# A change to a kernel

A Trainium2 kernel in raw Bass. Each change is traced through the code before it is run; then its result is given, and at the end why.

## The inputs

The reference program's inputs, by name, type and shape:

~~~text
L0_attn_x: float32 [2, 1024, 512]
L0_attn_Wu: float32 [512, 512]
L0_attn_bu: float32 [512]
L0_attn_Wv: float32 [512, 512]
L0_attn_bv: float32 [512]
L0_attn_Wg1: float32 [128, 512]
L0_attn_bg1: float32 [128]
L0_attn_Wg2: float32 [512, 128]
L0_attn_bg2: float32 [512]
L0_attn_conv_w: float32 [512, 1, 3]
L0_attn_conv_b: float32 [512]
L0_ffn_gate_weight: float32 [8, 512]
L0_ffn_wi: float32 [8, 512, 2048]
L0_ffn_wo: float32 [8, 2048, 512]
~~~

## The kernel

This version passes the check below. Parts that the changes do not touch are left out, as marked.

~~~python
from contextlib import ExitStack
import concourse.bass as bass
from concourse import mybir
ALU = mybir.AluOpType
ACT = mybir.ActivationFunctionType
F32 = mybir.dt.float32
F32R = mybir.dt.float32r
BF16 = mybir.dt.bfloat16
I32 = mybir.dt.int32
AX_X = mybir.AxisListType.X
P = 128
BATCH, SEQ, D = 2, 1024, 512
T = BATCH * SEQ
TILES = T // P
DC = D // P
E, INTER = 8, 2048
CAP = 320
SLOTS = E * CAP
PARTS = [(0, 128), (128, 128), (256, 64)]
WIDTHS = range(240, CAP + 1, 16)
GROUP = 4
GROUPS = TILES // GROUP
# ... lines 23 to 28 stand in the diff
DH = D // 4
ROW = D + 4
W_COL, STD_COL, MEAN_COL, TOKEN_COL = range(D, ROW)
EPS = 1e-5
KB = 1024
GATE0, BU0, BV0, BG20, CB0, BG10, CW0, SMALL = 0, 32, 36, 40, 44, 48, 49, 64
def build_kernel(nc, x, wuT, wvT, wg1T, wg2T, small_in, wi, wo, out):
    x_tiles = x.rearrange("b (n p) d -> p (b n) d", p=P)
    out_tiles = out[0:T, :].rearrange("(n p) d -> p n d", p=P)
    disp = nc.dram_tensor("disp", [SLOTS + T, ROW], F32, kind="Internal").ap()
    x1 = nc.dram_tensor("x1", [T + SLOTS, D], F32, kind="Internal").ap()
    with ExitStack() as ctx:
        base = (nc.sbuf_base + 31) // 32 * 32
        top = [base]
        def at(name, shape, dt, offset):
            return nc.alloc_sbuf_tensor_at(name, shape, dt, offset=offset)
        def size(shape, dt):
            n = 2 if dt is BF16 else 4
            for s in shape[1:]:
# ... lines 48 to 54 left out
        xt = put("xt", [P, TILES, D], F32)
        a_xn = top[0]
        xn = put("xn", [P, TILES, ROW], F32)
        wu = [put(f"wu{k}", [P, DC, D], F32R) for k in "hl"]
        wv = [put(f"wv{k}", [P, DC, D], F32R) for k in "hl"]
        wg1 = [put(f"wg1{k}", [P, DC, DH], F32R) for k in "hl"]
        wg2 = [put(f"wg2{k}", [P, D], F32R) for k in "hl"]
        ident = put("ident", [P, P], F32)
        tri = put("tri", [P, P], BF16)
        ones = put("ones", [P, P], BF16)
# ... lines 65 to 75 left out
        taken = put("taken", [P, E + 1], I32)
        slot_rows = put("slot_rows", [P, SLOTS // P], F32)
        res_row = put("res_row", [P, len(PARTS)], I32)
        slot_w = put("slot_w", [P, len(PARTS)], F32)
# ... lines 80 to 87 left out
        woh = put("woh", [P, 2, ICS, D], F32R)
        wol = put("wol", [P, 2, ICS, D], F32R)
        a_gel = top[0]
        gel = put("gel", [P, 2, ICS, CAP], F32)
        hth = put("hth", [P, 2, ICS, CAP], F32R)
        htl = put("htl", [P, 2, ICS, CAP], F32R)
        dth = put("dth", [P, DC, CAP], F32R)
        dtl = put("dtl", [P, DC, CAP], F32R)
        dtok = put("dtok", [P, len(PARTS), ROW], F32)
        eoT = put("eoT", [P, DC, CAP], F32)
# ... lines 98 to 100 left out
        xr = at("xr", [P, len(PARTS), D], F32, a_xn)
        eotok = at("eotok", [P, len(PARTS), D], F32, a_xn + size(xr.shape, F32))
        raw_u = [at(f"raw_u{k}", [P, DC, D], F32, a_xt + 8 * KB * k) for k in range(2)]
        raw_g1 = at("raw_g1", [P, DC, DH], F32, a_xt + 16 * KB)
        raw_g2 = at("raw_g2", [P, D], F32, a_xt + 18 * KB)
# ... lines 106 to 129 left out
        before = put("before", [P, GROUPS + 1, E], BF16)
        so_far = put("so_far", [P, E], F32)
        assert max(top[0], ffn_top) <= nc.sbuf_usable_end, (top[0], ffn_top, nc.sbuf_usable_end)
        acc = [ctx.enter_context(nc.psum_tensor(f"acc{k}", [P, 512], F32)) for k in range(4)]
        psH = [ctx.enter_context(nc.psum_tensor(f"psH{k}", [P, 512], F32)) for k in range(2)]
        psT = [ctx.enter_context(nc.psum_tensor(f"psT{k}", [P, 512], F32)) for k in range(2)]
        ps_logitT = [acc[k][0:E, :] for k in (0, 1)]
        ps_logit = [acc[k][:, 0:GROUP * E] for k in (0, 1)]
        ps_rank = [acc[k][:, 0:GROUP * E] for k in (2, 3)]
        def sem(name):
            return ctx.enter_context(nc.semaphore(name))
        class Layer:
            def __init__(self, n):
# ... lines 143 to 151 left out
                self.lgT_copied = sem(f"lgT_copied{n}")
                self.lg_turned = sem(f"lg_turned{n}")
                self.lg_copied = sem(f"lg_copied{n}")
                self.diff_done = sem(f"diff_done{n}")
                self.exp_done = sem(f"exp_done{n}")
                self.oh_done = sem(f"oh_done{n}")
                self.before_done = sem(f"before_done{n}")
                self.rank_done = sem(f"rank_done{n}")
                self.rank_used = sem(f"rank_used{n}")
                self.taken_done = sem(f"taken_done{n}")
                self.rows_done = sem(f"rows_done{n}")
                self.scattered = sem(f"scattered{n}")
                self.wi_in = [sem(f"wi_in{n}_{k}") for k in range(2)]
                self.wo_in = [sem(f"wo_in{n}_{k}") for k in range(2)]
                self.wi_hi = sem(f"wi_hi{n}")
                self.wi_lo = sem(f"wi_lo{n}")
                self.wo_hi = sem(f"wo_hi{n}")
                self.wo_lo = sem(f"wo_lo{n}")
                self.h_ready = sem(f"h_ready{n}")
# ... lines 171 to 177 stand in the diff
                self.tokT_done = sem(f"tokT_done{n}")
                self.dt_hi = sem(f"dt_hi{n}")
                self.dt_lo = sem(f"dt_lo{n}")
                self.outT_done = sem(f"outT_done{n}")
                self.rows_set = sem(f"rows_set{n}")
                self.meta = sem(f"meta{n}")
                self.may_send = sem(f"may_send{n}")
                self.xr_done = sem(f"xr_done{n}")
                self.out_dve = sem(f"out_dve{n}")
                self.kept = sem(f"kept{n}")
                self.res_out = sem(f"res_out{n}")
                self.eotok_free = sem(f"eotok_free{n}")
        layers = [Layer(0), Layer(1)]
        x_tile = [sem(f"x_tile{j}") for j in range(GROUP)]
        x_in = [sem(f"x_in{g}") for g in range(1, GROUPS)]
        small_loaded = sem("small_loaded")
        w_raw_in = sem("w_raw_in")
        uv_hi = sem("uv_hi")
        uv_lo = sem("uv_lo")
        g_hi = sem("g_hi")
        g_lo = sem("g_lo")
# ... lines 199 to 209 left out
        n_xT = sem("n_xT")
        n_pad = sem("n_pad")
        n_xTh = sem("n_xTh")
        n_xTl = sem("n_xTl")
        p_ring = sem("p_ring")
        a_h = sem("a_h")
        d_hh = sem("d_hh")
        d_hl = sem("d_hl")
        a_gate = sem("a_gate")
        d_ug = sem("d_ug")
        d_vg = sem("d_vg")
        d_glob = sem("d_glob")
        a_glh = sem("a_glh")
        d_gll = sem("d_gll")
        a_conv = sem("a_conv")
        d_tap = sem("d_tap")
        d_conv = sem("d_conv")
        p_conv = sem("p_conv")
        d_addc = sem("d_addc")
# ... lines 229 to 236 stand in the diff
        def i_u(g, c):
            return i_gate(g, c) + 1
        def i_v(g, c):
            return i_gate(g, c) + (3 if c == DC - 1 and g < GROUPS - 1 else 2)
        def i_h(g):
            return i_u(g - 1, DC - 1) + 1 if g else 0
        def convT(g, c):
            return xn[:, GROUP * g + c, 0:D]
        @block.sync
        def _(sp):
            sp.dma_start(small[:, :], small_in).then_inc(small_loaded, 16)
            for j in range(GROUP):
                sp.dma_start(xt[:, j, :], x_tiles[:, j, :]).then_inc(x_tile[j], 16)
            for g in range(1, GROUPS):
                sp.dma_start(xt[:, g * GROUP:(g + 1) * GROUP, :],
                             x_tiles[:, g * GROUP:(g + 1) * GROUP, :]).then_inc(x_in[g - 1], 16)
            sp.wait_ge(dve_const, 1)
            for k in range(4):
                rows = SLOTS // 4
                sp.dma_start(disp[k * rows:(k + 1) * rows, 0:TOKEN_COL].rearrange("(p r) d -> p r d", p=P),
                             zeros[:, :].rearrange("p (r d) -> p r d", d=TOKEN_COL)).then_inc(zero_out, 16)
            def load_wi(s, e, u, k):
                sp.dma_start(raw_wi[k][:, :, :],
                             wi[bass.ds(e, 1), :, u * UNIT:(u + 1) * UNIT]
                             .rearrange("a (c p) i -> p (a c) i", p=P)).then_inc(s.wi_in[k], 16)
            def load_wo(s, e, u, k):
                sp.dma_start(raw_wo[k][:, :, :],
                             wo[bass.ds(e, 1), u * UNIT:(u + 1) * UNIT, :]
                             .rearrange("a (c p) d -> p (a c) d", p=P)).then_inc(s.wo_in[k], 16)
            def load_tokens(s, e):
                sp.dma_start(dtok[:, 0:2, :], disp[bass.ds(e * CAP, 256), :]
                             .rearrange("(c p) d -> p c d", p=P)).then_inc(s.dtok_in, 16)
                sp.dma_start(dtok[0:64, 2, :], disp[bass.ds(e * CAP + 256, 64), :]).then_inc(s.dtok_in, 16)
            for n, s in enumerate(layers):
# ... lines 271 to 286 left out
                def next_tokens(e, following, s=s):
                    sp.wait_ge(s.tokT_done, DC * e + DC)
                    sp.wait_ge(s.xr_done, 3 * e + 3)
                    sp.wait_ge(s.meta, 4 * e + 4)
                    load_tokens(s, following)
                def ahead(e, k, s=s):
                    if k == 2:
                        next_tokens(e, e + 1)
                    done = e * STEPS + 2 * (k + 1)
# ... lines 296 to 304 left out
                if n == 0:
                    sp.wait_ge(s.xn_done, GROUPS)
                    sp.wait_ge(s.xn_done0, 1)
                    sp.dma_start(raw_u[0][:, :, :], wuT.rearrange("(c p) r -> p c r", p=P)).then_inc(w_raw_in, 16)
                    sp.dma_start(raw_u[1][:, :, :], wvT.rearrange("(c p) r -> p c r", p=P)).then_inc(w_raw_in, 16)
                    sp.dma_start(raw_g1[:, :, :], wg1T.rearrange("(c p) r -> p c r", p=P)).then_inc(w_raw_in, 16)
                    sp.dma_start(raw_g2[:, :], wg2T).then_inc(w_raw_in, 16)
                with sp.Fori(1, E - 1) as e:
# ... lines 313 to 317 left out
                if n == 0:
                    sp.wait_ge(uv_lo, 2 * DC)
                    sp.wait_ge(g_lo, 2)
# ... lines 321 to 329 left out
        def _(pool):
            pool.memset(ident[:, :], 0.0).then_inc(pool_const, 1)
            pool.memset(tri[:, :], 1.0).then_inc(pool_const, 1)
            pool.memset(ones[:, :], 1.0).then_inc(pool_const, 1)
            pool.memset(expo[:, :], -0.5).then_inc(pool_const, 1)
            pool.wait_ge(pool_const, 4)
            pool.affine_select(out=ident[:, :], in_=ident[:, :], compare_op=ALU.not_equal, fill=1.0,
# ... lines 337 to 341 left out
            pool.iota(slot0[:, :, :], [[CAP, E], [0, GROUP]], base=-1, channel_multiplier=0,
# ... lines 343 to 353 left out
            def columns(g, s):
                pool.wait_ge(s.rstd_done, 2 * g + 2)
                q = slice(g * GROUP, (g + 1) * GROUP)
                pool.tensor_tensor(xn[:, q, STD_COL], var[:, q], rstd[:, q], ALU.mult).then_inc(s.cols_done, 1)
                pool.tensor_copy(xn[:, q, MEAN_COL], mv[:, q, 0]).then_inc(s.cols_done, 1)
            def scatter(g, s):
# ... lines 360 to 368 left out
                for t in range(g * GROUP, (g + 1) * GROUP):
                    pool.indirect_dma_start(disp[:, :], bass.IndirectOffsetOnAxis(ap=to_row[:, t:t + 1], axis=0),
# ... lines 371 to 375 left out
            for n, s in enumerate(layers):
                pool.sem_inc(s.eotok_free, 1)
# ... lines 378 to 381 left out
                else:
                    pool.wait_ge(s0.dtok_in, 32 * (E + 1))
# ... lines 384 to 404 left out
                def expert(e, s=s, target=target):
                    pool.wait_ge(s.meta, 4 * e + 4)
                    pool.wait_ge(s.kept, 16 * (UNITS if s is s0 else GROUPS))
                    for i, (k, _) in enumerate(HELD):
                        m = PARTS[k][1]
                        pool.wait_ge(s.out_dve, 3 + 3 * e + i + 1)
                        pool.sem_inc(s.may_send, 1)
                        pool.indirect_dma_start(target[:, :],
                                                bass.IndirectOffsetOnAxis(ap=res_row[0:m, k:k + 1], axis=0),
                                                eotok[0:m, k, :], None).then_inc(s.res_out, 16)
                    pool.wait_ge(s.res_out, 48 * e + 48)
                    pool.sem_inc(s.eotok_free, 1)
                with pool.Fori(0, E) as e:
                    expert(e)
        @block.scalar
        def _(act):
            copy = ACT.Copy
            for n, s in enumerate(layers):
                act.sem_inc(s.gelu_done, ICS)
                act.sem_inc(s.eoT_done, 1)
                def norm(g, rstd_sem, xn_sem, tiles=GROUP):
                    act.wait_ge(rstd_sem, 2 * (g + 1))
                    for t in range(g * GROUP, g * GROUP + tiles):
                        ins = act.activation(xn[:, t, 0:D], xt[:, t, :], ACT.Identity,
                                             bias=shift[:, t:t + 1], scale=rstd[:, t:t + 1])
                    ins.then_inc(xn_sem, 1)
                def copy_tokens(g, s=s):
                    for c in range(DC):
# ... lines 433 to 435 left out
                        act.activation(xTt[:, g % 2, c, :], psT[c % 2][:, :], copy).then_inc(s.xT_copied, 1)
# ... lines 437 to 444 left out
                    if n == 0 or g >= 2:
                        copy_tokens(g)
                    if n == 0 and g + 1 < GROUPS:
                        norm(g + 1, s.rstd_done, s.xn_done)
                    if g >= 2:
                        exps(g - 2)
                exps(GROUPS - 2)
                exps(GROUPS - 1)
                act.preload_act_table(ACT.Gelu)
                def wi_split(e, step, s=s):
                    k = (step // 2) % 2
                    if step % 2 == 0:
                        act.wait_ge(s.wi_in[k], 32 * e + 16 * (step // 4 + 1))
                    act.wait_ge(s.h_ready, ICS * STEPS * e + ICS * (step + 1))
                    act.activation(wih[:, step % 2, :, :],
                                   raw_wi[k][:, :, (step % 2) * HALF:(step % 2 + 1) * HALF],
                                   copy).then_inc(s.wi_hi, 1)
                def wo_split(e, step, s=s):
# ... lines 463 to 516 stand in the diff
                if n == 1:
                    break
                nxt = layers[1]
                def place(g):
                    return 1 + (g % 2) * GT
                def take_xT(g):
                    if g == 2:
                        act.wait_ge(d_tap, 2 * DC)
                    if g == 3:
                        act.wait_ge(d_conv, 2 * DC)
                    if g >= 2:
                        act.wait_ge(p_ring, i_v(g - 2, DC - 1) + 1)
                    for c in range(DC):
                        act.wait_ge(n_T, DC * g + c + 1)
                        act.activation(xT[:, c, place(g):place(g) + GT], psT[c % 2][:, :], copy).then_inc(n_xT, 1)
                        act.wait_ge(n_xT, DC * g + c + 1)
                        act.activation(xTh[g % 2][:, c, :], xT[:, c, place(g):place(g) + GT],
                                       copy).then_inc(n_xTh, 1)
                def conv_mid(g):
                    for c in range(DC):
                        act.activation(convT(g, c), xT[:, c, place(g):place(g) + GT], ACT.Identity,
                                       bias=small[:, CB0 + c:CB0 + c + 1],
                                       scale=small[:, CW0 + 3 * c + 1:CW0 + 3 * c + 2]).then_inc(a_conv, 1)
                def relu(g):
# ... lines 541 to 543 left out
                    act.activation(hid[:, :], acc[i_h(g) % 4][:, :], ACT.Relu,
                                   bias=small[:, BG10:BG10 + 1]).then_inc(a_h, 1)
                def glob_hi(i):
                    g, c = divmod(i, DC)
# ... lines 548 to 550 left out
                    act.activation(glh[:, g % 2, c, :], vg[c % 2][:, :], copy).then_inc(a_glh, 1)
# ... lines 552 to 554 left out
                for g in range(GROUPS):
                    more = g + 1 < GROUPS
                    for c in range(DC):
# ... lines 558 to 561 left out
                        act.activation(gate[:, :], acc[i_gate(g, c) % 4][:, :], ACT.Sigmoid,
                                       bias=small[:, BG20 + c:BG20 + c + 1]).then_inc(a_gate, 1)
# ... lines 564 to 584 left out
        def _(dve):
            seq = [0]
            def then(ins):
                ins.then_inc(dve_seq, 1)
# ... lines 589 to 591 left out
            def lo(out, full, hi):
                return dve.tensor_tensor(out, full, hi.bitcast(F32), ALU.subtract)
# ... lines 594 to 606 left out
            def norm_half(rstd_sem, xn0_sem):
                dve.wait_ge(rstd_sem, 1)
                for t in range(GROUP // 2, GROUP):
                    ins = dve.tensor_scalar(xn[:, t, 0:D], xt[:, t, :], mv[:, t, 0:1], rstd[:, t:t + 1],
                                            ALU.subtract, ALU.mult)
                ins.then_inc(xn0_sem, 1)
# ... lines 613 to 615 left out
            def route(g, s):
# ... lines 617 to 641 left out
                if old:
                    then(dve.reciprocal(t4[:, b, 3, :], t4[:, b, 2, :]))
                    then(dve.tensor_scalar(t4[:, b, 6, :], t4[:, b, 4, :], float(CAP), None, ALU.is_le))
# ... lines 645 to 671 left out
            def all_taken(s):
                dve.wait_ge(s.rank_done, GROUPS + 1)
                dve.tensor_copy(taken[:, 0:E], ps_logit[0][:, 0:E]).then_inc(s.taken_done, 1)
# ... lines 675 to 678 left out
            then(dve.memset(taken[:, E:E + 1], 0))
            then(dve.memset(one_col[:, :], 1.0))
            for n, s in enumerate(layers):
                dve.sem_inc(s.ht_lo, 2)
                dve.sem_inc(s.out_dve, 3)
                if n == 0:
                    start_count(s)
                    moments(0, s.var_done, x_tile)
                    norm_half(s.rstd_done, s.xn_done0)
                    for g in range(1, GROUPS):
                        moments(g, s.var_done, [x_in[g - 1]] * GROUP)
                    dve.wait_ge(pool_const, 10)
                for g in range(n, GROUPS + 1):
                    route(g, s)
                all_taken(s)
                if n == 0:
                    dve.wait_ge(s.taken_done, 1)
                    for bank in (*acc, *psH):
                        then(dve.memset(bank[:, :], 0.0))
                def wi_split(e, step, s=s):
                    k = (step // 2) % 2
                    dve.wait_ge(s.wi_hi, STEPS * e + step + 1)
                    lo(wil[:, step % 2, :, :], raw_wi[k][:, :, (step % 2) * HALF:(step % 2 + 1) * HALF],
                       wih[:, step % 2, :, :]).then_inc(s.wi_lo, 1)
                def wo_split(e, step, s=s):
                    k = (step // 2) % 2
# ... lines 705 to 737 stand in the diff
                                dve.tensor_copy(slot_w[0:m, parts], dtok[0:m, parts, W_COL]).then_inc(s.meta, 1)
# ... lines 739 to 758 stand in the diff
                    expert(e, False)
                expert(E - 1, True)
                if n == 1:
                    break
                nxt = layers[1]
                def place(g):
                    return 1 + (g % 2) * GT
                def xT_lo(g):
                    for c in range(DC):
                        dve.wait_ge(n_xTh, DC * g + c + 1)
                        if c == 0 and g >= 2:
                            dve.wait_ge(p_ring, i_v(g - 2, DC - 1) + 1)
                        lo(xTl[g % 2][:, c, :], xT[:, c, place(g):place(g) + GT],
                           xTh[g % 2][:, c, :]).then_inc(n_xTl, 1)
                def split_h(g):
                    dve.wait_ge(a_h, g + 1)
                    dve.tensor_copy(hh[:, :], hid[:, :]).then_inc(d_hh, 1)
                    dve.wait_ge(d_hh, g + 1)
                    lo(hl[:, :], hid[:, :], hh[:, :]).then_inc(d_hl, 1)
                def glob_lo(i):
                    g, c = divmod(i, DC)
                    dve.wait_ge(a_glh, i + 1)
                    lo(gll[:, g % 2, c, :], vg[c % 2][:, :], glh[:, g % 2, c, :]).then_inc(d_gll, 1)
                def adds(w):
                    dve.wait_ge(p_conv, w + 1)
                    dve.tensor_tensor(xt[:, w, :], psT[w % 2][:, :], xt[:, w, :], ALU.add).then_inc(d_addc, 1)
                    dve.wait_ge(p_uv, w + 1)
                    dve.wait_ge(d_addc, w + 1)
                    dve.tensor_tensor(xt[:, w, :], psH[w % 2][:, :], xt[:, w, :], ALU.add).then_inc(d_addu, 1)
                def chain(g, c):
# ... lines 789 to 793 left out
                    dve.scalar_tensor_tensor(ug[:, :], acc[i_u(g, c) % 4][:, :], small[:, BU0 + c:BU0 + c + 1],
# ... lines 795 to 806 left out
                    dve.scalar_tensor_tensor(vg[c % 2][:, :], acc[i_v(g, c) % 4][:, :],
# ... lines 808 to 841 left out
                        if c == 2:
                            if more:
                                xT_lo(g + 1)
                            if g >= 2:
                                next_moments(g - 2)
                        if c == 3:
                            tap(g, 2)
                glob_lo(DC * GROUPS - 1)
                adds(GROUP * (GROUPS - 1) - 1)
                next_moments(GROUPS - 2)
                start_count(nxt)
                for j in range(GROUP):
                    adds(GROUP * (GROUPS - 1) + j)
                next_moments(GROUPS - 1)
                route(0, nxt)
        @block.tensor
        def _(pe):
            def product(out, lhs, rhs, first, last):
                (lh, ll), (rh, rl) = lhs, rhs
# ... lines 861 to 866 stand in the diff
                if k >= 2:
                    pe.wait_ge(*turned[k - 2])
                turned.append((freed_by, value))
                return psT[k % 2]
            tokens = pe.alloc_register("tokens")
# ... lines 872 to 878 stand in the diff
                        pe.wait_ge(s.xn_done0, 1)
                    for c in range(DC):
                        to = turn_bank(s.xT_copied, DC * g + c + 1)
                        for j in range(GROUP):
                            ins = pe.transpose(to[:, j * P:(j + 1) * P],
                                               xn[:, GROUP * g + j, c * P:(c + 1) * P], ident[:, :])
                        ins.then_inc(s.xT_done, 1)
                def logits(g, s=s):
                    pe.wait_ge(s.xT_copied, DC * g + DC)
                    if g == 0:
                        if s is layers[0]:
                            pe.wait_ge(small_loaded, 16)
                        else:
                            pe.wait_ge(d_vg, DC * GROUPS)
                    if g >= 2:
                        pe.wait_ge(s.lg_copied, g - 1)
                    for c in range(DC):
                        ins = pe.matmul(ps_logitT[g % 2], small[:, GATE0 + c * E:GATE0 + (c + 1) * E],
                                        xTt[:, g % 2, c, :], start=(c == 0), stop=(c == DC - 1))
                    ins.then_inc(s.logits_done, 1)
                def logits_by_tokens(g, s=s):
                    pe.wait_ge(s.lgT_copied, g + 1)
                    for j in range(GROUP):
                        ins = pe.transpose(ps_logit[g % 2][:, j * E:(j + 1) * E], lgT[:, j * P:(j + 1) * P],
                                           ident[0:E, 0:E])
                    ins.then_inc(s.lg_turned, 1)
                def ranks(g, s=s):
# ... lines 906 to 910 left out
                        pe.wait_ge(s.rank_used, g - 1)
                    pe.matmul(out, tri[:, :], ohb[:, a], start=True, stop=False)
                    for k in range(1, GROUP):
                        pe.matmul(out[:, :, k:], ones[:, :], ohb[:, a, :, 0:GROUP - k], start=False, stop=False)
                    pe.matmul(out, ones[:, :], before[:, g, :].unsqueeze(2).to_broadcast(each),
                              start=False, stop=True).then_inc(s.rank_done, 1)
                if n == 0:
                    turn(0)
                for g in range(GROUPS):
                    if n == 0 or g >= 1:
                        logits(g)
                        if g + 1 < GROUPS:
                            turn(g + 1)
                        logits_by_tokens(g)
                    if g >= 1:
                        ranks(g - 1)
                ranks(GROUPS - 1)
                pe.wait_ge(s.before_done, GROUPS + 1)
# ... lines 929 to 995 stand in the diff
                        return
                    half = len(widths) // 2
                    with pe.If_lt(tokens, widths[half - 1] + 1):
                        at_width(e, widths[:half])
# ... lines 1000 to 1009 stand in the diff
                def bank(freed_by, value):
                    u = len(used)
                    if u >= 4:
                        pe.wait_ge(*used[u - 4])
                    used.append((freed_by, value))
                    return acc[u % 4][:, :]
                turned.clear()
                def turn_group(g):
                    pe.wait_ge(n_xn, g + 1)
                    if g == 0:
                        pe.wait_ge(n_xn0, 1)
                    for c in range(DC):
                        to = turn_bank(n_xT, DC * g + c + 1)
                        for j in range(GROUP):
                            ins = pe.transpose(to[:, j * P:(j + 1) * P],
                                               xn[:, GROUP * g + j, c * P:(c + 1) * P], ident[:, :])
                        ins.then_inc(n_T, 1)
                def turn_conv(g, j):
                    if j == 0:
                        pe.wait_ge(d_conv, DC * (g + 1))
                    to = turn_bank(d_addc, GROUP * g + j + 1)
                    for c in range(DC):
                        ins = pe.transpose(to[:, c * P:(c + 1) * P], convT(g, c)[:, j * P:(j + 1) * P],
                                           ident[:, :])
                    ins.then_inc(p_conv, 1)
                def times_wu(g, j):
# ... lines 1036 to 1042 left out
                    for c in range(DC):
                        ins = product(psH[j % 2][:, :], (glh[:, a, c, q], gll[:, a, c, q]),
                                      (wu[0][:, c, :], wu[1][:, c, :]), c == 0, c == DC - 1)
                    ins.then_inc(p_uv, 1)
                def hidden(g):
                    a = g % 2
                    to = bank(a_h, g + 1)
                    for c in range(DC):
                        pe.wait_ge(n_xTl, DC * g + c + 1)
                        ins = product(to, (wg1[0][:, c, :], wg1[1][:, c, :]), (xTh[a][:, c, :], xTl[a][:, c, :]),
                                      c == 0, c == DC - 1)
                    ins.then_inc(p_ring, 1)
                def projection(g, w, c, freed_by):
                    a = g % 2
                    to = bank(freed_by, DC * g + c + 1)
                    r = slice(c * P, (c + 1) * P)
                    for k in range(DC):
                        ins = product(to, (w[0][:, k, r], w[1][:, k, r]), (xTh[a][:, k, :], xTl[a][:, k, :]),
                                      k == 0, k == DC - 1)
                    ins.then_inc(p_ring, 1)
                nxt = layers[1]
                turn_group(0)
                pe.wait_ge(g_lo, 2)
                pe.wait_ge(uv_lo, 2 * DC)
                hidden(0)
                for g in range(GROUPS):
                    more = g + 1 < GROUPS
                    for c in range(DC):
                        if c == 0:
                            pe.wait_ge(d_hl, g + 1)
                        to = bank(a_gate, DC * g + c + 1)
                        r = slice(c * P, (c + 1) * P)
                        product(to, (wg2[0][:, r], wg2[1][:, r]), (hh[:, :], hl[:, :]), True, True).then_inc(p_ring, 1)
                        projection(g, wu, c, d_ug)
                        if c == DC - 1 and more:
                            hidden(g + 1)
                        projection(g, wv, c, d_vg)
# ... lines 1080 to 1094 left out
def kernel(L0_attn_x, L0_attn_Wu, L0_attn_bu, L0_attn_Wv, L0_attn_bv, L0_attn_Wg1, L0_attn_bg1, L0_attn_Wg2,
# ... lines 1096 to 1126 left out
    out = nc.dram_tensor("out_x", (T + SLOTS, D), F32, kind="ExternalOutput").ap()
    build_kernel(nc, *args, out)
    return run_bass_kernel_spmd(nc, [sent], core_ids=[0]).results[0]["out_x"][0:T].reshape(BATCH, SEQ, D)
~~~

## The check

Each version is built for the chip and then run in the instruction-level simulator with its race detector on. The run must end, and the outputs must be finite and agree with the reference within bounds. A version can fail by a data race, a semaphore race, a deadlock, NaN or inf, wrong values, a read of memory that it has not written, or a refusal by the build. The simulator fills memory that was never written with NaN and refuses most reads of bytes that still belong to an earlier tile.

## Change 1, to the kernel above

~~~diff
--- before.py
+++ after.py
@@ -23,6 +23,7 @@
 GT = GROUP * P
 UNIT = 512
 UNITS = INTER // UNIT
+PAIRS = INTER // 512
 HALF = 256
 STEPS = INTER // HALF
 ICS = HALF // P
@@ -171,7 +172,7 @@
                 self.gelu_done = sem(f"gelu_done{n}")
                 self.ht_hi = sem(f"ht_hi{n}")
                 self.ht_lo = sem(f"ht_lo{n}")
-                self.mm2_done = sem(f"mm2_done{n}")
+                self.mm2a_done = sem(f"mm2a_done{n}")
                 self.acc_done = sem(f"acc_done{n}")
                 self.eoT_done = sem(f"eoT_done{n}")
                 self.dtok_in = sem(f"dtok_in{n}")
@@ -229,8 +230,8 @@
         p_uv = sem("p_uv")
         d_addu = sem("d_addu")
         block = ctx.enter_context(nc.Block())
-        FIRST = (psT[0], psT[1], acc[2], acc[3])
-        HELD = [(0, psT[0]), (2, psH[1]), (1, psT[1])]
+        TURNED = (acc[0], acc[1], psH[1], psH[0])
+        HELD = [(2, psH[1]), (0, psT[0]), (1, psT[1])]
         RING = 1 + 3 * DC
         def i_gate(g, c):
             return 1 + RING * g + 3 * c
@@ -463,54 +464,61 @@
                     k = (step // 2) % 2
                     if step % 2 == 0:
                         act.wait_ge(s.wo_in[k], 32 * e + 16 * (step // 4 + 1))
-                    act.wait_ge(s.mm2_done, STEPS * e + step + 1)
+                        act.wait_ge(s.mm2a_done, PAIRS * e + step // 2 + 1)
+                    else:
+                        act.wait_ge(s.acc_done, DC * (PAIRS * e + step // 2 + 1))
                     act.activation(woh[:, step % 2, :, :],
                                    raw_wo[k][:, (step % 2) * ICS:(step % 2 + 1) * ICS, :],
                                    copy).then_inc(s.wo_hi, 1)
-                def tokens(e, c, s=s, bank=None):
+                def tokens(e, c, s=s):
                     act.wait_ge(s.tokT_done, DC * e + c + 1)
-                    act.activation(dth[:, c, :], (bank or psT[c % 2])[:, 0:CAP], copy).then_inc(s.dt_hi, 1)
+                    act.activation(dth[:, c, :], TURNED[c][:, 0:CAP], copy).then_inc(s.dt_hi, 1)
                 wi_split(0, 0)
                 wi_split(0, 1)
                 for c in range(DC):
-                    tokens(0, c, bank=FIRST[c])
+                    tokens(0, c)
                 wo_split(0, 0)
+                def gelus(e, step, s=s):
+                    act.wait_ge(s.ht_lo, STEPS * e + step + 1)
+                    for j in range(ICS):
+                        ic = ICS * step + j
+                        act.wait_ge(s.h_ready, 2 * ICS + ICS * STEPS * e + ic + 1)
+                        act.activation(gel[:, step % 2, j, :], psH[j][:, 0:CAP],
+                                       ACT.Gelu).then_inc(s.gelu_done, 1)
+                def mixer_weights(i):
+                    if i == 0:
+                        act.wait_ge(w_raw_in, 64)
+                        act.activation(wg1[0][:, :, :], raw_g1[:, :, :], copy).then_inc(g_hi, 1)
+                        act.activation(wg2[0][:, :], raw_g2[:, :], copy).then_inc(g_hi, 1)
+                    for step in (2 * i, 2 * i + 1):
+                        k, c = divmod(step, DC)
+                        act.activation((wu, wv)[k][0][:, c, :], raw_u[k][:, c, :], copy).then_inc(uv_hi, 1)
                 def expert(e, last, s=s):
-                    for step in range(STEPS):
-                        act.wait_ge(s.ht_lo, STEPS * e + step + 1)
-                        for j in range(ICS):
-                            ic = ICS * step + j
-                            act.wait_ge(s.h_ready, 2 * ICS + ICS * STEPS * e + ic + 1)
-                            act.activation(gel[:, step % 2, j, :], psH[j][:, 0:CAP],
-                                           ACT.Gelu).then_inc(s.gelu_done, 1)
-                        if step == STEPS - 1:
-                            tokens(e + 1, 0)
-                            tokens(e + 1, 1)
-                        if not last or step + 2 < STEPS:
-                            wi_split(e, step + 2)
-                        if step == STEPS - 1:
-                            tokens(e + 1, 2)
-                            tokens(e + 1, 3)
-                        if not last or step + 1 < STEPS:
-                            wo_split(e, step + 1)
-                        if 1 <= step <= len(PARTS):
-                            k = step - 1
-                            m = PARTS[k][1]
+                    for i in range(PAIRS):
+                        a, b = 2 * i, 2 * i + 1
+                        wo_split(e, b)
+                        gelus(e, a)
+                        if not last or a + 2 < STEPS:
+                            wi_split(e, a + 2)
+                        gelus(e, b)
+                        if not last or b + 2 < STEPS:
+                            wi_split(e, b + 2)
+                        if i < len(PARTS):
+                            m = PARTS[i][1]
                             act.wait_ge(s.out_dve, 3 + 3 * e)
                             act.wait_ge(s.dtok_in, 32 * e + 32)
-                            act.activation(xr[0:m, k, :], dtok[0:m, k, 0:D], ACT.Identity,
-                                           bias=dtok[0:m, k, MEAN_COL:MEAN_COL + 1],
-                                           scale=dtok[0:m, k, STD_COL:STD_COL + 1]).then_inc(s.xr_done, 1)
+                            act.activation(xr[0:m, i, :], dtok[0:m, i, 0:D], ACT.Identity,
+                                           bias=dtok[0:m, i, MEAN_COL:MEAN_COL + 1],
+                                           scale=dtok[0:m, i, STD_COL:STD_COL + 1]).then_inc(s.xr_done, 1)
                         if last and s is layers[0]:
-                            k, c = divmod(step, DC)
-                            if step == 0:
-                                act.wait_ge(w_raw_in, 64)
-                                act.activation(wg1[0][:, :, :], raw_g1[:, :, :], copy).then_inc(g_hi, 1)
-                                act.activation(wg2[0][:, :], raw_g2[:, :], copy).then_inc(g_hi, 1)
-                            act.activation((wu, wv)[k][0][:, c, :], raw_u[k][:, c, :], copy).then_inc(uv_hi, 1)
-                    for c in range(DC):
-                        act.wait_ge(s.acc_done, DC * e + c + 1)
+                            mixer_weights(i)
+                        if not last or a + 2 < STEPS:
+                            wo_split(e, a + 2)
+                    for c in range(DC):
+                        act.wait_ge(s.acc_done, DC * (PAIRS * e + PAIRS) + c + 1)
                         act.activation(eoT[:, c, :], acc[c][:, 0:CAP], copy).then_inc(s.eoT_done, 1)
+                    for c in range(DC):
+                        tokens(e + 1, c)
                 with act.Fori(0, E - 1) as e:
                     expert(e, False)
                 expert(E - 1, True)
@@ -705,33 +713,45 @@
                     dve.wait_ge(s.wo_hi, STEPS * e + step + 1)
                     lo(wol[:, step % 2, :, :], raw_wo[k][:, (step % 2) * ICS:(step % 2 + 1) * ICS, :],
                        woh[:, step % 2, :, :]).then_inc(s.wo_lo, 1)
-                def tokens(e, c, s=s, bank=None):
+                def tokens(e, c, s=s):
                     dve.wait_ge(s.dt_hi, DC * e + c + 1)
-                    lo(dtl[:, c, :], (bank or psT[c % 2])[:, 0:CAP], dth[:, c, :]).then_inc(s.dt_lo, 1)
+                    lo(dtl[:, c, :], TURNED[c][:, 0:CAP], dth[:, c, :]).then_inc(s.dt_lo, 1)
                 wi_split(0, 0)
                 wi_split(0, 1)
                 for c in range(DC):
-                    tokens(0, c, bank=FIRST[c])
+                    tokens(0, c)
                 wo_split(0, 0)
+                def hidden_split(e, step, s=s):
+                    k = step % 2
+                    dve.wait_ge(s.gelu_done, ICS + ICS * (STEPS * e + step + 1))
+                    if k == 0:
+                        dve.wait_ge(s.mm2a_done, PAIRS * e + step // 2 + 1)
+                    else:
+                        dve.wait_ge(s.acc_done, DC * (PAIRS * e + step // 2 + 1))
+                    dve.tensor_copy(hth[:, k, :, :], gel[:, k, :, :]).then_inc(s.ht_hi, 1)
+                    dve.wait_ge(s.ht_hi, STEPS * e + step + 1)
+                    lo(htl[:, k, :, :], gel[:, k, :, :], hth[:, k, :, :]).then_inc(s.ht_lo, 1)
+                def mixer_weights(i):
+                    if i == 0:
+                        dve.wait_ge(g_hi, 2)
+                        lo(wg1[1][:, :, :], raw_g1[:, :, :], wg1[0][:, :, :]).then_inc(g_lo, 1)
+                        lo(wg2[1][:, :], raw_g2[:, :], wg2[0][:, :]).then_inc(g_lo, 1)
+                    for step in (2 * i, 2 * i + 1):
+                        k, c = divmod(step, DC)
+                        dve.wait_ge(uv_hi, step + 1)
+                        w = (wu, wv)[k]
+                        lo(w[1][:, c, :], raw_u[k][:, c, :], w[0][:, c, :]).then_inc(uv_lo, 1)
                 def expert(e, last, s=s):
-                    for step in range(STEPS):
-                        k = step % 2
-                        dve.wait_ge(s.gelu_done, ICS + ICS * (STEPS * e + step + 1))
-                        dve.wait_ge(s.mm2_done, STEPS * e + step + 1)
-                        dve.tensor_copy(hth[:, k, :, :], gel[:, k, :, :]).then_inc(s.ht_hi, 1)
-                        dve.wait_ge(s.ht_hi, STEPS * e + step + 1)
-                        lo(htl[:, k, :, :], gel[:, k, :, :], hth[:, k, :, :]).then_inc(s.ht_lo, 1)
-                        if step == STEPS - 1:
-                            tokens(e + 1, 0)
-                            tokens(e + 1, 1)
-                        if not last or step + 2 < STEPS:
-                            wi_split(e, step + 2)
-                        if step == STEPS - 1:
-                            tokens(e + 1, 2)
-                            tokens(e + 1, 3)
-                        if not last or step + 1 < STEPS:
-                            wo_split(e, step + 1)
-                        if step == 2:
+                    for i in range(PAIRS):
+                        a, b = 2 * i, 2 * i + 1
+                        wo_split(e, b)
+                        hidden_split(e, a)
+                        if not last or a + 2 < STEPS:
+                            wi_split(e, a + 2)
+                        hidden_split(e, b)
+                        if not last or b + 2 < STEPS:
+                            wi_split(e, b + 2)
+                        if i == 1:
                             dve.wait_ge(s.dtok_in, 32 * e + 32)
                             dve.wait_ge(s.eotok_free, e + 1)
                             for m, parts in ((P, slice(0, 2)), (PARTS[2][1], slice(2, 3))):
@@ -739,20 +759,17 @@
                                 dve.tensor_copy(res_row[0:m, parts], dtok[0:m, parts, TOKEN_COL]
                                                 ).then_inc(s.meta, 1)
                         if last and s is layers[0]:
-                            k, c = divmod(step, DC)
-                            if step == 0:
-                                dve.wait_ge(g_hi, 2)
-                                lo(wg1[1][:, :, :], raw_g1[:, :, :], wg1[0][:, :, :]).then_inc(g_lo, 1)
-                                lo(wg2[1][:, :], raw_g2[:, :], wg2[0][:, :]).then_inc(g_lo, 1)
-                            dve.wait_ge(uv_hi, step + 1)
-                            w = (wu, wv)[k]
-                            lo(w[1][:, c, :], raw_u[k][:, c, :], w[0][:, c, :]).then_inc(uv_lo, 1)
+                            mixer_weights(i)
+                        if not last or a + 2 < STEPS:
+                            wo_split(e, a + 2)
+                    for c in range(DC):
+                        tokens(e + 1, c)
                     dve.wait_ge(s.eotok_free, e + 1)
                     dve.wait_ge(s.meta, 4 * e + 4)
                     dve.wait_ge(s.xr_done, 3 * e + 3)
                     for i, (k, bank) in enumerate(HELD):
                         m = PARTS[k][1]
-                        dve.wait_ge(s.outT_done, 3 * e + i + 1)
+                        dve.wait_ge(s.outT_done, e + 1)
                         dve.scalar_tensor_tensor(eotok[0:m, k, :], bank[0:m, :], slot_w[0:m, k:k + 1],
                                                  xr[0:m, k, :], ALU.mult, ALU.add).then_inc(s.out_dve, 1)
                 with dve.Fori(0, E - 1) as e:
@@ -861,6 +878,11 @@
                 pe.matmul(out, lh, rh, start=first, stop=False)
                 pe.matmul(out, lh, rl, start=False, stop=False)
                 return pe.matmul(out, ll, rh, start=False, stop=last)
+            def onto(out, lhs, rhs):
+                (lh, ll), (rh, rl) = lhs, rhs
+                pe.matmul(out, lh, rh, start=False, stop=False, skip_group_check=True)
+                pe.matmul(out, lh, rl, start=False, stop=False, skip_group_check=True)
+                return pe.matmul(out, ll, rh, start=False, stop=False, skip_group_check=True)
             turned = []
             def turn_bank(freed_by, value):
                 k = len(turned)
@@ -872,7 +894,8 @@
             pe.wait_ge(pool_const, 10)
             for n, s in enumerate(layers):
                 pe.sem_inc(s.h_ready, 2 * ICS)
-                pe.sem_inc(s.mm2_done, 2)
+                pe.sem_inc(s.mm2a_done, 1)
+                pe.sem_inc(s.acc_done, DC)
                 def turn(g, s=s):
                     pe.wait_ge(s.xn_done, g + 1)
                     if g == 0 and s is layers[0]:
@@ -929,67 +952,64 @@
                 pe.wait_ge(s.lg_copied, GROUPS)
                 pe.matmul(ps_logit[0][:, 0:E], ones[:, :], before[:, GROUPS, :],
                           start=True, stop=True).then_inc(s.rank_done, 1)
-                def turn_tokens(e, c, s=s, bank=None):
-                    pe.wait_ge(s.dtok_in, 32 * e + 32)
-                    if c >= 2 and not bank:
-                        pe.wait_ge(s.dt_lo, DC * e + c - 1)
+                def turn_tokens(e, c, s=s):
                     for k, (q, m) in enumerate(PARTS):
-                        ins = pe.transpose((bank or psT[c % 2])[:, q:q + m], dtok[0:m, k, c * P:(c + 1) * P], ident[0:m, 0:m])
+                        ins = pe.transpose(TURNED[c][:, q:q + m], dtok[0:m, k, c * P:(c + 1) * P], ident[0:m, 0:m])
                     ins.then_inc(s.tokT_done, 1)
-                def mm1(e, step, w, s=s):
-                    k = step % 2
+                def clear_acc():
+                    for c in range(DC):
+                        pe.matmul(acc[c][:, 510:512], ones[:, :], ones[:, 0:2], start=True, stop=True)
+                def mm1(e, step, k, w, s=s):
                     pe.wait_ge(s.wi_lo, STEPS * e + step + 1)
                     for j in range(ICS):
-                        ic = ICS * step + j
-                        if step > 0:
-                            pe.wait_ge(s.gelu_done, ICS * STEPS * e + ic + 1)
-                        if ic == 1:
-                            pe.wait_ge(s.out_dve, 3 * e + 2)
+                        pe.wait_ge(s.gelu_done, ICS * (STEPS * e + step) + j + 1)
+                        if k == 0 and j == 1:
+                            pe.wait_ge(s.out_dve, 3 * e + 1)
                         for c in range(DC):
                             i = slice(j * P, (j + 1) * P)
+                            if k == 0 and j == 0:
+                                pe.wait_ge(s.dt_lo, DC * e + c + 1)
                             ins = product(psH[j][:, 0:w], (wih[:, k, c, i], wil[:, k, c, i]),
                                           (dth[:, c, 0:w], dtl[:, c, 0:w]), c == 0, c == DC - 1)
                         ins.then_inc(s.h_ready, 1)
-                def mm2(e, step, w, s=s):
-                    k = step % 2
+                def mm2(e, step, k, w, s=s):
                     pe.wait_ge(s.wo_lo, STEPS * e + step + 1)
                     pe.wait_ge(s.ht_lo, 2 + STEPS * e + step + 1)
                     for c in range(DC):
                         for j in range(ICS):
                             d = slice(c * P, (c + 1) * P)
-                            ins = product(acc[c][:, 0:w], (woh[:, k, j, d], wol[:, k, j, d]),
-                                          (hth[:, k, j, 0:w], htl[:, k, j, 0:w]),
-                                          step == 0 and j == 0, step == STEPS - 1 and j == ICS - 1)
-                        if step == STEPS - 1 and c < DC - 1:
+                            ins = onto(acc[c][:, 0:w], (woh[:, k, j, d], wol[:, k, j, d]),
+                                       (hth[:, k, j, 0:w], htl[:, k, j, 0:w]))
+                        if k == 1:
                             ins.then_inc(s.acc_done, 1)
-                    return ins
+                    if k == 0:
+                        ins.then_inc(s.mm2a_done, 1)
                 def turn_out(e, s=s):
-                    pe.wait_ge(s.dt_lo, DC * (e + 1) + DC)
+                    pe.wait_ge(s.out_dve, 3 * e + 3)
                     for c in range(DC):
                         pe.wait_ge(s.eoT_done, 1 + DC * e + c + 1)
-                        for i, (k, bank) in enumerate(HELD):
+                        for k, bank in HELD[1:]:
                             q, m = PARTS[k]
-                            ins = pe.transpose(bank[0:m, c * P:(c + 1) * P], eoT[:, c, q:q + m], ident[:, :])
-                            if c == 0 and i == 0:
-                                ins.then_inc(s.mm2_done, 1)
-                            if c == DC - 1:
-                                ins.then_inc(s.outT_done, 1)
+                            pe.transpose(bank[0:m, c * P:(c + 1) * P], eoT[:, c, q:q + m], ident[:, :])
+                    pe.wait_ge(s.dt_lo, DC * e + DC + 3)
+                    clear_acc()
+                    k, bank = HELD[0]
+                    q, m = PARTS[k]
+                    for c in range(DC):
+                        ins = pe.transpose(bank[0:m, c * P:(c + 1) * P], eoT[:, c, q:q + m], ident[:, :])
+                    ins.then_inc(s.outT_done, 1)
                 pe.wait_ge(s.wi_lo, 1)
+                pe.wait_ge(s.dtok_in, 32)
                 for c in range(DC):
-                    turn_tokens(0, c, bank=FIRST[c])
+                    turn_tokens(0, c)
+                pe.wait_ge(s.dt_lo, 2)
+                clear_acc()
                 def expert(e, w):
-                    mm1(e, 0, w)
-                    for step in range(1, STEPS):
-                        mm1(e, step, w)
-                        if step == STEPS - 1:
-                            turn_tokens(e + 1, 0)
-                            turn_tokens(e + 1, 1)
-                        mm2(e, step - 1, w).then_inc(s.mm2_done, 1)
-                    turn_tokens(e + 1, 2)
-                    turn_tokens(e + 1, 3)
-                    pe.reg_load(tokens, taken[0:1, bass.ds(e + 1, 1)])
-                    mm2(e, STEPS - 1, w).then_inc(s.acc_done, 1)
-                    turn_out(e)
+                    with pe.Fori(0, PAIRS) as i:
+                        mm1(e, 2 * i, 0, w)
+                        mm1(e, 2 * i + 1, 1, w)
+                        mm2(e, 2 * i, 0, w)
+                        mm2(e, 2 * i + 1, 1, w)
                 def at_width(e, widths):
                     if len(widths) == 1:
                         expert(e, widths[0])
@@ -1000,10 +1020,16 @@
                     with pe.Else():
                         at_width(e, widths[half:])
                 pe.wait_ge(s.taken_done, 1)
-                pe.wait_ge(s.dt_lo, DC)
                 pe.reg_load(tokens, taken[0:1, 0:1])
                 with pe.Fori(0, E) as e:
                     at_width(e, WIDTHS)
+                    pe.wait_ge(s.dtok_in, 32 * e + 64)
+                    for c in range(DC):
+                        if c < 2:
+                            pe.wait_ge(s.eoT_done, 1 + DC * e + c + 1)
+                        turn_tokens(e + 1, c)
+                    turn_out(e)
+                    pe.reg_load(tokens, taken[0:1, bass.ds(e + 1, 1)])
                 if n == 1:
                     break
                 used = []
~~~

### Trace

1. The diff, hunk by hunk.
- `PAIRS = INTER // 512` = 4. STEPS = 8, ICS = 2, DC = 4, E = 8.
- `mm2_done` becomes `mm2a_done`.
- `FIRST` goes; `TURNED = (acc[0], acc[1], psH[1], psH[0])` names the banks of the turned tokens. `HELD` now begins with `(2, psH[1])`.
- ScalarE: pairs of steps, waits on `mm2a_done` and `acc_done`, `tokens` reads `TURNED[c]`, and next-expert tokens follow the eoT copies.
- VectorE: the same pairing; `tokens` reads `TURNED[c]`; one `outT_done` per expert.
- TensorE: `onto` (no start), preset counts, `clear_acc`, new `mm1`, `mm2`, `turn_out`, an inner `Fori` over pairs, and tokens turned after `at_width`. The former `pe.wait_ge(s.dt_lo, DC)` before the expert loop is removed.

2. Do the preset counts line up for the weight splits? `mm2a_done` starts at 1: `wo_split(0,0)` wants 1 and `wo_split(0,2)` wants 2, which `mm2(0,0)` supplies. `acc_done` starts at 4: `wo_split(0,1)` wants 4, and `wo_split(0,3)` wants 8, reached when `mm2` of step 1 has added one for each c. The last, `wo_split(e,7)`, wants 4·(4e+4), reached by the mm2 of step 5. `hidden_split` uses the same numbers for hth and htl. These close.

3. Do the gelu counts line up? `gelu_done` starts at 2. `mm1` at step s, half j wants 2(8e+s)+j+1. The gelu of step s−1, half j leaves 2+2(s−1)+j+1 = 2s+j+1 at e = 0. So psH[j] is rewritten only after its earlier gelu read. `h_ready` starts at 4 and `gelus` wants 4+16e+ic+1, the product just made. It closes.

4. Can a pair hang? Pair i: TensorE runs mm1 a and mm1 b, which need gelus a, not hidden b; then mm2 a needs `ht_lo` ≥ 2+8e+a+1. ScalarE goes wo_split b, gelus a, wi_split a+2, gelus b, wi_split b+2; VectorE follows in the same order. `gelus(e,a)` wants `ht_lo` ≥ 8e+a+1 against a preset of 2, which is step a−2. For the middle trip i = 2, wi_split 6 needs the fourth wi unit. Part of the SP body `ahead` is left out; its printed head puts `next_tokens` at k == 2 and xr's third copy comes in pair 2. No cycle shows in the printed lines.

5. Does accumulation without start hold? `onto` relies on bits cleared by `clear_acc`, a start matmul into columns 510:512 of each acc bank. The Trainium skill's PSUM page says first_mm clears the bits of the whole 2 KiB bank over the quadrants written; with M = 128 all four quadrants are cleared. Matmuls in 0:w then overwrite once and add afterwards. w ≤ 320, so columns 510:512 are apart. Turned tokens in acc[0] and acc[1] set bits, but `clear_acc` comes after `pe.wait_ge(s.dt_lo, 2)`, when both are read. In later experts `eoT_done` up to 1+4e+4 and `dt_lo` ≥ 4e+7 precede it. It closes.

6. Who frees the token banks before the first expert? TensorE issues `turn_tokens(0, c)` for c = 0..3, so chunk 2 lies in psH[1] and chunk 3 in psH[0], columns 0:320. Chunk 3's readers are ScalarE's `act.activation(dth[:, c, :], TURNED[c][:, 0:CAP], copy)` and then VectorE's `lo(dtl[:, c, :], TURNED[c][:, 0:CAP], dth[:, c, :]).then_inc(s.dt_lo, 1)`. Its last read is marked by `dt_lo` = 4.
TensorE then waits `dt_lo` ≥ 2, clears acc, waits `taken_done`, loads the width and enters `mm1(0, 0, 0, w)`. With j = 0, c = 0 it meets `pe.wait_ge(s.dt_lo, DC * e + c + 1)`, value 1, already met. The product goes to `psH[j][:, 0:w]` = psH[0], with start.
So psH[0] is overwritten once `dt_lo` is 2, while chunk 3 needs 4.

7. Does another wait cover that write? `wi_lo` ≥ 1 comes from VectorE's `wi_split(0, 0)`, which stands before its tokens. `taken_done` comes from `all_taken`, earlier still. `gelu_done` ≥ 1 is met by the preset of 2. The waits for c = 1, 2, 3 stand after the first product, which has already written the bank. None orders the chunk-3 reads before the write. The removed `pe.wait_ge(s.dt_lo, DC)` would have.

8. Does the same hold later? In `turn_out(e)`, `pe.wait_ge(s.dt_lo, DC * e + DC + 3)` frees chunks 0, 1 and 2, as needed for the HELD transposes into psH[1]; chunk 3 needs 4e+8. The next expert's `mm1` first wants 4(e+1)+1, already below 4e+7. `out_dve` guards only j = 1, psH[1]. So e = 1 to 7 repeat the hole.

9. How likely is a real overlap? At `dt_lo` = 2 VectorE has two 320-column subtractions from PSUM left, while TensorE has four short matmuls, a register load and branches. Overlap or close succession is plausible. Under the PSUM page, a TensorE write beside a VectorE or ScalarE read in one bank and quadrant is a collision, and a late read takes product values as token lows. Either way nothing orders the pair.

10. The other new accesses. psH[1] as HELD bank 0: transposed after `dt_lo` ≥ 4e+7, so chunk 2 is read; VectorE reads after `outT_done` ≥ e+1, and `mm1` j = 1 waits `out_dve` ≥ 3e+1, the first HELD read. psT[0] and psT[1] are rewritten after `out_dve` ≥ 3e+3. acc[0] and acc[1] take new tokens after their `eoT_done`. `turn_tokens` into psH follows the last gelus, since mm2 of step 7 needs `ht_lo`, which follows them. The mixer weights at steps 2i and 2i+1 cover 0..7. All close.

11. Weighing: the one fault is chunk 3 in psH[0], unprotected from the first product of `mm1(0, 0)`, met at the first expert on every schedule as an unordered pair. Wrong token lows would be its consequence. The forecast is a data race on PSUM bank psH[0] between TensorE's write and VectorE's (possibly also ScalarE's) read.

Verdict before the run: it fails with a data race (chance of passing: 5 in 100).

### Result

The version failed with a data race.

~~~text
PsumBankConflict: PSUM bank conflict (core 0): PE WRITE(psH0) and the earlier DVE READ(psH0) both use PSUM bank 4, partitions 0-31, and nothing orders them: the earlier instruction is DVE instruction #152 and engine PE is only synchronized with DVE instructions through #150.
Prior Instruction I-1994 : DVE TensorTensor wait:S[dt_hi0]>=4 out=[dt.float32r@dtl_92_set+960:[[1280, 128], [1, 320]]] in=[dt.float32@psH0_set:[[512, 128], [1, 320]], dt.float32@dth_91_set+960:[[1280, 128], [1, 320]]] op=AluOpType.subtract  update:S[dt_lo0]++1
Current Instruction I-4017 :  PE Matmult wait:S[dt_lo0]>=R[PE_tmp_4014] out=[dt.float32@psH0_set:[[512, 128], [1, 288]]] in=[dt.float32r@dth_91_set:[[1280, 128], [1, 288]], dt.float32r@wih_84_set:[[2048, 128], [1, 128]]] start_tensor_calc=True stop_tensor_calc=False tile_size=(128, 128) tile_position=(0, 0) 
~~~

## Trying a fix

Step 6 found this: DVE #152, reading `dtl_92_set+960` (chunk 3) from psH0, is unordered with PE's 288-column write, since #150 is chunk 1, `dt_lo` = 2. The first product must wait for DC*e + DC; `mm1` also covers step 8's later experts.

~~~diff
--- before.py
+++ after.py
@@ -968,6 +968,6 @@
                         for c in range(DC):
                             i = slice(j * P, (j + 1) * P)
-                            if k == 0 and j == 0:
-                                pe.wait_ge(s.dt_lo, DC * e + c + 1)
+                            if k == 0 and j == 0 and c == 0:
+                                pe.wait_ge(s.dt_lo, DC * e + DC)
                             ins = product(psH[j][:, 0:w], (wih[:, k, c, i], wil[:, k, c, i]),
                                           (dth[:, c, 0:w], dtl[:, c, 0:w]), c == 0, c == DC - 1)
~~~

The first product of every expert now follows `dt_lo` = 4e+4, so both engines have read chunk 3, VectorE's subtraction having waited for ScalarE's copy. VectorE issues those four subtractions without needing anything from that `mm1`, so no cycle arises, and later pairs find the count met. The remaining risk is a second fault behind the first: the unstarted accumulation after `clear_acc`, or a left-out SP wait. The printed counts close, so passing is likely. Chance of passing: 85 in 100.

The patched version passed the check.

The pass confirms that the wait orders psH[0]'s first write behind all four subtractions; the patched version was not run on a chip. It cures the fault, since that write needs chunk 3 read. Running products beside later token splits was never safe here: every product with `j == 0` writes psH[0], and chunk 3, split last, is read from there. Raising both earlier TensorE `dt_lo` waits, to `DC` and `DC * e + DC + 4`, would also serve. The try says that DVE #152 reads `dtl_92_set+960`; in the message that is its output, and its inputs are psH0 and `dth_91_set+960`.

## Why change 1 failed

A wait for an operand chunk does not by itself free the bank that the product writes. The race detector's message shows the rule in the simulator, and the PSUM page states the one behind it: two engines on one bank and quadrant at once collide, and the hardware does not arbitrate.

Before the change, `pe.wait_ge(s.dt_lo, DC)` stood before the loop, `turn_out` waited for `DC * (e + 1) + DC`, and no tokens were turned into psH[0].

A chip could therefore get wrong token lows or error 1004; not run.

The trace in hindsight. The forecast of a data race was right, and steps 6 and 7 decided it.

Step 8's repeat in later experts was not reached by the failing run, but the code shows it: `turn_out` secures 4e+7 where 4e+8 is needed.

Step 4 rested partly on the left-out body of `ahead`. The pass of the patched version, which differs only in the wait, settles that doubt for the simulator. Step 9's overlap on a chip stays not run.

To carry over. When data moves into a PSUM bank that a later stage writes, check that the first write there waits for every earlier reader of the same bank and quadrants, and not just for the operand chunk it consumes.
